# Row prefetch every fourth round with two landing buffers, and zeroing of the sum banks moved from ScalarE to TensorE

A Trainium2 kernel in raw Bass, reviewed for correctness before it was run.

## The reference

~~~python
import numpy as np
import jax
import jax.numpy as jnp
def _softmax(x, axis=-1):
    return jax.nn.softmax(x, axis=axis)
def _gelu(x):
    return jax.nn.gelu(x, approximate=True)
def _silu(x):
    return jax.nn.silu(x)
def _sigmoid(x):
    return jax.nn.sigmoid(x)
def _layernorm(x, axis=-1, eps=1e-05):
    m = jnp.mean(x, axis=axis, keepdims=True)
    v = jnp.var(x, axis=axis, keepdims=True)
    return (x - m) / jnp.sqrt(v + eps)
def _scatter_add(tgt, idx, src, axis=0):
    return tgt.at[idx].add(src)
def _segment_sum(src, seg, n):
    return jax.ops.segment_sum(src, seg, n)
kernel_name = 'mk_gnn_resnorm_d1_gnn_r8_119b18'
def setup_inputs(seed: int=0):
    np.random.seed(seed)
    _w = jnp.asarray
    def _rec_inputs():
        import jax
        import jax.numpy as jnp
        _gk = jax.random.key(seed)
        x = -0.0003713 + 1 * jax.random.normal(jax.random.fold_in(_gk, 1), (12500, 128), jnp.float32)
        _s = jax.random.randint(jax.random.fold_in(_gk, 2), (100000,), 0, 12500, jnp.int32)
        _d = jax.random.randint(jax.random.fold_in(_gk, 3), (100000,), 0, 12500, jnp.int32)
        _loop = jnp.arange(12500, dtype=jnp.int32)
        src = jnp.concatenate([_s, _d, _loop])
        dst = jnp.concatenate([_d, _s, _loop])
        _o = jnp.argsort(dst, stable=True)
        src = src[_o]
        dst = dst[_o]
        edge_type_8 = jax.random.randint(jax.random.fold_in(_gk, 12), (212500,), 0, 8, jnp.int32)
        return (x, src, dst, edge_type_8)
    x, src, dst, edge_type_8 = _rec_inputs()
    def _L0_gnn_setup():
        import jax, jax.numpy as jnp
        import numpy as np
        N_NODES = 12500
        N_EDGES = 75000
        HID = 128
        N_ETYPES = 8
        key = jax.random.key(seed)
        ks = jax.random.split(key, 10)
        s = 1.0 / np.sqrt(HID)
        return {'h': jax.random.normal(ks[0], (N_NODES, HID), dtype=jnp.float32), 'edge_index': jax.random.randint(ks[1], (2, N_EDGES), 0, N_NODES, dtype=jnp.int64), 'edge_type': jax.random.randint(ks[2], (N_EDGES,), 0, N_ETYPES, dtype=jnp.int64), 'message_W': jax.random.uniform(ks[3], (N_ETYPES, HID, HID), jnp.float32, -s, s), 'message_b': jax.random.uniform(ks[4], (N_ETYPES, HID), jnp.float32, -s, s), 'gru_w_ih': jax.random.uniform(ks[5], (3 * HID, HID), jnp.float32, -s, s), 'gru_w_hh': jax.random.uniform(ks[6], (3 * HID, HID), jnp.float32, -s, s), 'gru_b_ih': jax.random.uniform(ks[7], (3 * HID,), jnp.float32, -s, s), 'gru_b_hh': jax.random.uniform(ks[8], (3 * HID,), jnp.float32, -s, s)}
    _L0_gnn_all = _L0_gnn_setup()
    _L0_gnn_in = {k: v for k, v in _L0_gnn_all.items() if k in ('message_W', 'message_b', 'gru_w_ih', 'gru_w_hh', 'gru_b_ih', 'gru_b_hh')}
    del _L0_gnn_all
    return {'x': x, 'src': src, 'dst': dst, 'edge_type_8': edge_type_8, 'L0_gnn_message_W': _L0_gnn_in['message_W'], 'L0_gnn_message_b': _L0_gnn_in['message_b'], 'L0_gnn_gru_w_ih': _L0_gnn_in['gru_w_ih'], 'L0_gnn_gru_w_hh': _L0_gnn_in['gru_w_hh'], 'L0_gnn_gru_b_ih': _L0_gnn_in['gru_b_ih'], 'L0_gnn_gru_b_hh': _L0_gnn_in['gru_b_hh']}
def reference(x, src, dst, edge_type_8, L0_gnn_message_W, L0_gnn_message_b, L0_gnn_gru_w_ih, L0_gnn_gru_w_hh, L0_gnn_gru_b_ih, L0_gnn_gru_b_hh):
    import jax
    import jax.numpy as jnp
    def _L0_gnn_ref(h, edge_index, edge_type, message_W, message_b, gru_w_ih, gru_w_hh, gru_b_ih, gru_b_hh):
        import jax, jax.numpy as jnp
        import numpy as np
        N_NODES = 12500
        N_EDGES = 75000
        HID = 128
        N_ETYPES = 8
        num_nodes = h.shape[0]
        src, dst = (edge_index[0], edge_index[1])
        all_msgs = jnp.einsum('nh,thd->ntd', h, message_W) + message_b
        msg = all_msgs[src, edge_type]
        messages = jax.ops.segment_sum(msg, dst, num_segments=num_nodes)
        gi = messages @ gru_w_ih.T + gru_b_ih
        gh = h @ gru_w_hh.T + gru_b_hh
        i_r, i_z, i_n = jnp.split(gi, 3, axis=-1)
        h_r, h_z, h_n = jnp.split(gh, 3, axis=-1)
        r = jax.nn.sigmoid(i_r + h_r)
        z = jax.nn.sigmoid(i_z + h_z)
        n = jnp.tanh(i_n + r * h_n)
        return (1.0 - z) * n + z * h
    edge_index = jnp.stack([src, dst])
    x = _layernorm(x + _L0_gnn_ref(x, edge_index, edge_type_8, L0_gnn_message_W, L0_gnn_message_b, L0_gnn_gru_w_ih, L0_gnn_gru_w_hh, L0_gnn_gru_b_ih, L0_gnn_gru_b_hh), axis=-1)
    return x
_drawn_inputs = setup_inputs
def setup_inputs(seed=0):
    import zlib
    import numpy as np
    out = dict(_drawn_inputs(seed))
    spreads = {}
    factors = {'L0_gnn_gru_b_ih': 4.308, 'L0_gnn_gru_b_hh': 5.666}
    for name, (base, spread) in spreads.items():
        noise = np.random.default_rng([zlib.crc32(name.encode()), seed]).standard_normal(out[name].shape)
        drawn = base * np.exp(spread * noise) if base else spread * noise
        out[name] = jnp.asarray(drawn.astype(out[name].dtype))
    for name, factor in factors.items():
        out[name] = (out[name] * factor).astype(out[name].dtype)
    return out
~~~

## The kernel before

This version passed the check below.

Parts that the change does not touch are left out, as marked.

~~~python
from contextlib import ExitStack
import concourse.bass as bass
from concourse import mybir
P = 128
F32 = mybir.dt.float32
BF16 = mybir.dt.bfloat16
I32 = mybir.dt.int32
ALU = mybir.AluOpType
ACT = mybir.ActivationFunctionType
AX = mybir.AxisListType.X
EPS = 1e-5
NEWTON = 3
def gnn_kernel(nc, x, src, dst, etype, w_msg, b_msg, w_ih, w_hh, b_ih, b_hh, out):
    ds = bass.ds
    NODES, HID = x.shape
    EDGES = src.shape[0]
    TYPES = w_msg.shape[0]
    NODE_TILES = -(-NODES // P)
    NODE_LAST = NODES - (NODE_TILES - 1) * P
    GATE = 3 * HID
    SPAN = 16
    CODES = SPAN * TYPES
    WINDOW = 64
    LAG = 2
    EARLY = 11
    EARLY_GROUPS = (6, 6, 5)
    EARLY_START = (0, 6, 12)
    EARLY_ROUND = 17
    EARLY_TILES = EARLY * EARLY_ROUND
    EARLY_EDGES = EARLY_TILES * P
    ROW_TILES = 12
    ROW_EDGES = 1625
    ROW_SLOTS = ROW_TILES * P
    ROWS = -(-(EDGES - EARLY_EDGES) // ROW_EDGES)
    ROW_REST = EDGES - EARLY_EDGES - (ROWS - 1) * ROW_EDGES
    PACKED_TILES = ROWS * ROW_TILES
    GROUPS = (6, 5, 5)
    START = (0, 6, 11)
    ROUND = 16
    LAST_TILES = -(-ROW_REST // P)
    USED_TILES = (ROWS - 1) * ROW_TILES + LAST_TILES
    ROUNDS = EARLY + USED_TILES // ROUND
    PACKED_COLS = (ROUNDS - EARLY + 1) * ROUND
    TILES = EARLY_TILES + PACKED_COLS
    LAST = ROUNDS - 1
    COLUMN = EARLY_TILES - EARLY * ROUND
    SPARE_TILE = USED_TILES - 1
    SPARE_COL = EARLY_TILES + SPARE_TILE
    SPARE_SLOT = ROUND
    LAST_WINDOW_TILE = SPARE_TILE - GROUPS[2]
    LAST_ROW, LAST_ROW_SLOT = divmod(LAST_WINDOW_TILE, ROW_TILES)
    assert PACKED_TILES <= PACKED_COLS and SPARE_TILE == (ROUNDS - EARLY) * ROUND and LAST == NODE_TILES - 1 and HID == P
    assert GROUPS[1] < EARLY_GROUPS[1] and SPARE_SLOT < EARLY_ROUND and ROWS == LAST_ROW + 2 and LAST_ROW_SLOT * P >= 512
    LAST_BOUND = -1000.0 * (NODES + LAST_ROW) + LAST * P
    SAMPLE = 16
    FETCH_EVERY = 6
    FETCH_AHEAD, FETCH_BEHIND = 16, 8
    FETCH_ROUNDS = tuple(range(EARLY + FETCH_EVERY, LAST, FETCH_EVERY))
    FETCH_SLOT = (ROUND - 1) % ROW_TILES
    FETCH_STEP = FETCH_EVERY * ROUND // ROW_TILES
    FETCH_TILE = GROUPS[2] - 1
    assert FETCH_EVERY * ROUND % ROW_TILES == 0 and (FETCH_EVERY - 1) * (FETCH_AHEAD + FETCH_BEHIND) + FETCH_BEHIND == P
    REACH = (P + SPAN + SAMPLE) // SAMPLE
    GROUP_REACH = ((EARLY_GROUPS[0] - 1) * P + WINDOW - SPAN + SAMPLE) // SAMPLE
    SAMPLES = ROW_EDGES // SAMPLE + 1
    PART = ROW_EDGES + 2
    WIDE = (SAMPLES - 1 + GROUP_REACH) * SAMPLE + 1
    OVER = WIDE - ROW_EDGES
    LOOPS_MAX = 127
    STAGES = 7
    SRC_BITS, TYPE_BITS, NEXT_BITS = 14, 3, 4
    SHIFT = SRC_BITS + TYPE_BITS + NEXT_BITS
    assert NODES <= 1 << SRC_BITS and LOOPS_MAX < 1 << STAGES and OVER <= ROW_EDGES
    PIECE = ROW_EDGES // 6
    LOOSE = 96
    BLOCKS = -(-EDGES // (P * P))
    EDGE_TILES = -(-EDGES // P)
    FULL = EDGES // P - (BLOCKS - 1) * P
    REST = EDGES % P
    PAD_ROW = NODES + P
    ACC_ROWS = (NODE_TILES + 1) * P
    assert PAD_ROW < ACC_ROWS and NODES + WINDOW <= ACC_ROWS
    LOTS = (0, 36 * P, 57 * P, 78 * P, ACC_ROWS)
    N_MESSAGES_ZERO = 4
    PARTS = 3
    APPLIED = 3 * WINDOW
    TURNED = APPLIED + HID
    TYPE_ROW = 2 * TYPES
    NO_LOOP = float(TYPES)
    acc = nc.dram_tensor("message_rows", (ACC_ROWS, HID), F32, kind="Internal").ap()
    ctx = ExitStack()
    with ctx:
        def sb(name, shape, dt=F32):
            return ctx.enter_context(nc.sbuf_tensor(name, shape, dt))
        def pb(name):
            return ctx.enter_context(nc.psum_tensor(name, [P, 512], F32))
        def sem(name):
            return ctx.enter_context(nc.semaphore(name))
# ... lines 99 to 137 left out
        N_BAD = 20
# ... lines 139 to 157 left out
        w_hh_T = sb("w_hh_T", [P, GATE])
        bi_row = sb("bi_row", [1, GATE])
        bh_row = sb("bh_row", [1, GATE])
        gate_bias = sb("gate_bias", [1, 512])
        bias_rest = sb("bias_rest", [1, 512])
        bias_part = [sb(f"bias_part{n}", [1, 512], BF16) for n in range(PARTS)]
        bias_parts = sb("bias_parts", [P, 512], BF16)
        rows012 = sb("rows012", [P, P], BF16)
        zeros_f = sb("zeros_f", [P, 512])
        messages_T = sb("messages_T", [P, ACC_ROWS])
        rows = sb("rows", [P, EARLY_ROUND, HID])
        rows_second = kinds_T[:, EARLY_TILES:TILES, :].rearrange("p t a -> p (t a)")[:, 0:EARLY_ROUND * HID].rearrange(
            "p (k d) -> p k d", d=HID)
        THIRD = ACC_ROWS - EARLY_ROUND * P
        assert THIRD >= LOTS[3]
        rows_third = messages_T[:, THIRD:ACC_ROWS].rearrange("p (k d) -> p k d", d=HID)
        b_wide = rows_second[:, 0:TYPES, :].rearrange("p t d -> p (t d)")
        node_mask = [sb(f"node_mask{c}", [P, n, WINDOW], BF16) for c, n in enumerate(EARLY_GROUPS)]
        type_mask = [sb(f"type_mask{c}", [P, n, P], BF16) for c, n in enumerate(EARLY_GROUPS)]
        onehot = [sb(f"onehot{c}", [P, n, CODES]) for c, n in enumerate(EARLY_GROUPS)]
        counts = sb("counts", [P, 3, WINDOW])
        loops = sb("loops", [1, P], BF16)
        END_COLS = WINDOW + HID
        last_sums = messages_T[:, 0:TYPES * END_COLS].rearrange("p (t n) -> p t n", t=TYPES)
        last_x_turned = messages_T[:, TYPES * END_COLS:TYPES * END_COLS + P]
        last_x_tile = messages_T[:, TYPES * END_COLS + P:TYPES * END_COLS + P + HID]
        last_messages = messages_T[:, LAST * P:(LAST + 1) * P]
        assert TYPES * END_COLS + P + HID <= (EARLY + 4) * P
        fetch_src = w_ih_rows[:, 0, :].bitcast(I32)
        fetch_index = bias_part[0][0:1, :].bitcast(I32).rearrange("o (s e) -> o s e", e=P)
        def sets(name, cols, dt=F32):
            return [sb(f"{name}{s}", [P, cols], dt) for s in range(2)]
        x_next = sb("x_next", [P, HID])
        x_turned = sb("x_turned", [P, P])
        x_T = sb("x_T", [P, P])
        messages = sb("messages", [P, P])
        x_tile = sets("x_tile", HID)
        out_tile = sets("out_tile", HID)
# ... lines 196 to 209 left out
        G_COLS = BLOCKS * P
# ... lines 211 to 280 left out
        packed_offset_ready = sem("packed_offset_ready")
        offset_spread = sem("offset_spread")
        offset_added = sem("offset_added")
        gathered = [sem(f"gathered{c}") for c in range(3)]
        gathered_ahead = [sem(f"gathered_ahead{c}") for c in range(3)]
        gathered_last = [sem(f"gathered_last{k}") for k in range(ROUND + 1)]
        masks_ready = [sem(f"masks_ready{c}") for c in range(3)]
        onehot_ready = [sem(f"onehot_ready{c}") for c in range(3)]
        tiles_done = [sem(f"tiles_done{c}") for c in range(3)]
        sums_read = [sem(f"sums_read{c}") for c in range(3)]
        sums_copied = [sem(f"sums_copied{c}") for c in range(3)]
        counted = sem("counted")
        counts_read = sem("counts_read")
        counts_copied = sem("counts_copied")
        applied = sem("applied")
        last_applied = sem("last_applied")
        last_tile_ready = sem("last_tile_ready")
        window_added = [sem(f"window_added{c}") for c in range(2)]
        added = sem("added")
# ... lines 300 to 347 left out
        N_FILLED = 3
        ROOT_STEPS = 3 + 2 * NEWTON
        PACK = ("rise", "differ", "first", "keep", "wrong", "worst", "shift", "next", "kinds", "low", "word",
                *(f"{name}{b}" for b in range(STAGES) for name in ("moves", "moved")),
                "src", "type", "next_kind", "shifts", "rel")
        AT = {name: 6 * (n + 1) for n, name in enumerate(PACK)}
        N_CONSTS = 7
        N_ZEROED = 9
        DST_DMAS, ROW_DMAS, N_WEIGHTS = 7, 4, 7
        N_TURNED = 4
        FIELDS = 4
        CHUNKS = ROW_TILES // 4
        FIELD_STEPS = {(EARLY - 3 + n // 6, n // 2 % 3): (n, n + 1) for n in range(0, 12, 2)}
        G_TURNS = [(a, b0, min(4, BLOCKS - b0)) for a in range(3) for b0 in range(0, BLOCKS, 4)]
        offset_lots = [(row, a, min(row.shape[1], SPARE_TILE + 1 - a))
                       for row, a in ((gate_bias, 0), (bias_rest, 512), (bi_row, 1024))]
        assert offset_lots[-1][1] + offset_lots[-1][2] == SPARE_TILE + 1
        def fetches(r):
            return isinstance(r, int) and r in FETCH_ROUNDS
        def load_flag(engine):
            engine.wait_ge(fits_ready, 1)
            return nc.values_load(fits[0:1, 0:1], engines=[engine.engine], min_val=0, max_val=1,
                                  skip_runtime_bounds_check_because="it is a product of comparisons")
# ... lines 371 to 382 left out
        def of(j):
            return int(isinstance(j, int) and j == NODE_TILES - 1)
        def each_round(engine, body, packed_body):
            for r in range(EARLY + 1):
                body(r)
            with engine.Fori(EARLY + 1, LAST) as r:
                packed_body(r)
        def each_node_tile(engine, body):
            body(0)
            with engine.Fori(1, NODE_TILES) as j:
# ... lines 393 to 402 left out
        def rz_done(j):
            alone = NODE_TILES - 2
            return j + 1 + alone if isinstance(j, int) and j >= alone else (j + 1) * 2
        def wait_used(engine, semaphore, count):
            if not (isinstance(count, int) and count == 0):
                engine.wait_ge(semaphore, count)
        @block.sync
        def _(sp):
# ... lines 411 to 448 left out
            sp.wait_ge(zeroed, N_ZEROED)
            sp.dma_start(w_ih_rows[:, :, :], w_ih.rearrange("(a p) h -> p a h", p=P)).then_inc(weights_in, 16)
            sp.dma_start(w_hh_rows[:, :, :], w_hh.rearrange("(a p) h -> p a h", p=P)).then_inc(weights_in, 16)
            sp.dma_start(w_type[:, :, :], w_msg.rearrange("t h d -> h t d")).then_inc(weights_in, 16)
            sp.dma_start(b_type[TYPE_ROW:TYPE_ROW + TYPES, :], b_msg).then_inc(weights_in, 16)
# ... lines 454 to 456 left out
            def load_x(j, n=P):
                wait_used(sp, xt_ready, j)
                sp.dma_start(x_next[0:n, :], x[ds(j * P, n), :]).then_inc(x_in, 16)
            def load_x_tile(j, n=P):
                wait_used(sp, out_ready, j)
                sp.dma_start(x_tile[0][0:n, :], x[ds(j * P, n), :]).then_inc(x_tile_in, 16)
            def load_bias():
                sp.wait_ge(bias_split, 1)
                for n in range(PARTS):
                    sp.dma_start(bias_parts[n:n + 1, :], bias_part[n][0:1, :]).then_inc(bias_in, 16)
            def store_out(j, n=P, s=0):
                sp.wait_ge(out_ready, j + 1)
                sp.dma_start(out[ds(j * P, n), :], out_tile[s][0:n, :]).then_inc(out_stored, 16)
            def load_fetch_index(m):
                row = (m + 1) * FETCH_STEP + 1
                sp.dma_start(fetch_index[0:1, m % 2, :], fetch_src[row:row + 1, :]).then_inc(fetch_index_in[m % 2], 16)
            def round_(r):
                load_x(r)
                store_out(r - LAG - 1)
                load_x_tile(r - LAG)
            flag = load_flag(sp)
            with sp.If(flag):
                last = NODE_TILES - 1
                load_x(0)
                load_x_tile(0)
                sp.dma_start(x_tile[1][0:NODE_LAST, :], x[last * P:NODES, :]).then_inc(last_x_tile_in, 16)
                load_bias()
                load_x(1)
# ... lines 485 to 495 left out
                sp.dma_start(loops_words.rearrange("o (p c) -> o p c", c=WINDOW),
                             zeros_f[0:ACC_ROWS // 2 // WINDOW, 0:WINDOW]).then_inc(loops_zero, 16)
                for r in range(EARLY - 1, EARLY + 1):
                    round_(r)
                sp.wait_ge(fetch_src_ready, 1)
                sp.wait_ge(bias_in, PARTS * 16)
                for m in range(2):
                    load_fetch_index(m)
                for r in range(EARLY + 1, LAST):
                    round_(r)
                    m = (r - EARLY) // FETCH_EVERY + 1
                    if fetches(r - 1) and m < len(FETCH_ROUNDS):
                        sp.wait_ge(tiles_done[2], r)
                        load_fetch_index(m)
                load_x(last, NODE_LAST)
                store_out(last - LAG - 1)
                load_x_tile(last - LAG)
                sp.dma_start(last_x_tile, x[(last - 1) * P:last * P, :]).then_inc(last_x_tile_in, 16)
                store_out(last - LAG)
                store_out(last - 1)
                store_out(last, NODE_LAST, 1)
                sp.wait_ge(out_stored, 16 * NODE_TILES)
            with sp.Else():
# ... lines 519 to 532 left out
                def load_acc(j):
                    wait_used(sp, g_acc_copied, j)
                    sp.dma_start(g_acc[:, :], acc[ds(j * P, P), :]).then_inc(g_acc_in, 16)
                def finish(j, n=P):
                    load_x(j, n)
# ... lines 538 to 547 left out
        def _(pool):
# ... lines 549 to 552 left out
            nc.gpsimd.iota(row_bound[:], pattern=[[4 * P // ROUND, 3]], base=P * (EARLY - LAG + 1),
                           channel_multiplier=ROW_TILES * P // ROUND).then_inc(consts, 1)
            nc.gpsimd.iota(spare_i[:], pattern=[[0, 1]], base=NODES, channel_multiplier=1).then_inc(consts, 1)
            pool.wait_ge(consts, 6)
            nc.gpsimd.affine_select(out=ident[:], in_=ident[:], compare_op=ALU.not_equal, fill=1.0, base=0,
# ... lines 558 to 589 left out
            with pool.If(flag):
# ... lines 591 to 595 left out
                for r in range(EARLY, ROUNDS):
                    gather_packed(r)
                pool.wait_ge(tiles_done[2], FETCH_ROUNDS[-1] + 1)
                gather(rows[:, SPARE_SLOT, :], src_T[:, SPARE_COL:SPARE_COL + 1], gathered_last[SPARE_SLOT])
            with pool.Else():
# ... lines 601 to 618 left out
        def _(act):
# ... lines 620 to 632 left out
            act.wait_ge(src_turned, 2)
            copy(src_T[:, P:EARLY_TILES], agg[0][:, 0:extra]).then_inc(src_ready, 1)
            act.wait_ge(early_type_in, 32)
            copy(type_f[:, 0, :], type_e[:, 0, :])
            copy(type_f[0:extra, 1, :], type_e[0:extra, 1, :]).then_inc(type_f_ready, 1)
            act.wait_ge(turned, 1)
            copy(rel_T[:, 0:EARLY_TILES], agg[1][:, 0:EARLY_TILES]).then_inc(turned_copied, 1)
            act.wait_ge(turned, 2)
            copy(kinds_T[:, 0:EARLY_TILES, 0], agg[2][:, 0:EARLY_TILES]).then_inc(turned_copied, 1)
            act.wait_ge(zeroed, 1)
            act.wait_ge(src_ready, 3)
# ... lines 644 to 646 left out
            def zero_lot(a):
                n = (LOTS[a + 1] - LOTS[a]) // P
                copy(messages_T[:, LOTS[a]:LOTS[a + 1]].rearrange("p (n w) -> p n w", w=P),
                     zeros_f[:, 0:P].unsqueeze(1).broadcast_to([P, n, P])).then_inc(messages_zero, 1)
            for a in range(1, len(LOTS) - 2):
                zero_lot(a)
            act.wait_ge(turned, 3)
            copy(w_ih_T[:, :], gates[:, 0:GATE]).then_inc(turned_copied, 1)
            act.wait_ge(turned, 4)
            copy(w_hh_T[:, :], msg[:, 0:GATE]).then_inc(turned_copied, 1)
            def zero_sums(c):
                return copy(agg[c][:, :], zeros_f[:, :])
            def zero_counts():
                return copy(cnt[:, 0:3 * WINDOW], zeros_f[:, 0:3 * WINDOW])
            def copy_sums(r, c):
                act.wait_ge(tiles_done[c], r + 1)
                wait_used(act, applied, r)
                last_window = isinstance(r, int) and r == LAST and c == 2
                to = last_sums[:, :, 0:WINDOW] if last_window else sums[:, :, c * WINDOW:(c + 1) * WINDOW]
                read = copy(to, agg[c][:, :].rearrange("p (n t) -> p t n", t=TYPES))
                if isinstance(r, int) and r == LAST:
                    read.then_inc(sums_copied[c], 1)
                else:
                    read.then_inc(sums_read[c], 1)
                    act.wait_ge(sums_read[c], r + 1)
                    zero_sums(c).then_inc(sums_copied[c], 1)
            def copy_counts(r):
                act.wait_ge(counted, r + 1)
                wait_used(act, applied, r)
                if since(r, EARLY):
                    act.wait_ge(loops_added, r - (EARLY - 1))
                if since(r, EARLY):
                    copy_turned(r - 1)
                read = copy(counts[:, :, :], cnt[:, 0:3 * WINDOW].rearrange("p (c n) -> p c n", c=3))
                if since(r, EARLY):
                    read.then_inc(counts_copied, 1)
                else:
                    read.then_inc(counts_read, 1)
                    if since(r, 1):
                        copy_turned(r - 1)
# ... lines 687 to 698 left out
            def copy_loops(r):
                act.wait_ge(loops_added, r - (EARLY - 2))
                if since(r, EARLY + 1):
                    act.wait_ge(spread_done, r - EARLY)
                copy(loops[:, :], loops_T[:, ds((r - 1) * P, P)]).then_inc(loops_ready, 1)
            def copy_messages(j, nodes_added):
                act.wait_ge(*nodes_added)
                wait_used(act, gates_ready, j)
                copy(messages[:, :], messages_T[:, ds(j * P, P)]).then_inc(messages_ready, 1)
            def finish_rz(j):
                s = of(j)
# ... lines 710 to 720 left out
                if not s:
                    wait_used(act, h_ready, j)
                nc.scalar.activation(update_room(j)[1][:, :], t_pre[s][:, :], ACT.Tanh).then_inc(n_ready, 1)
            def fields_as_floats(r):
                for n, name in ((0, "src"), (2, "type"), (3, "next_kind")):
                    act.wait_ge(packing, AT[name])
                    copy(part(n).bitcast(F32)[:, 0:ROW_SLOTS], part(n)[:, 0:ROW_SLOTS]).then_inc(fields_ready, 1)
                    if n == 0:
                        act.wait_ge(fields_ready, 1)
                        copy(fetch_src[0:ROWS, :], src_words[:, FETCH_SLOT * P:(FETCH_SLOT + 1) * P]).then_inc(fetch_src_ready, 1)
            def copy_field(n):
                field, chunk = divmod(n, CHUNKS)
                END = EARLY_TILES + PACKED_TILES
                act.wait_ge(fields_turned, n + 1)
                to = (src_T[:, EARLY_TILES:END], rel_T[:, EARLY_TILES:END],
                      kinds_T[:, EARLY_TILES:END, 0], kinds_T[:, EARLY_TILES:END, 1])[field]
                copy(to.rearrange("p (r k) -> p k r", k=ROW_TILES)[:, 4 * chunk:4 * chunk + 4, :],
                     turn[:, 0:4 * ROWS].rearrange("p (k r) -> p k r", k=4)).then_inc(fields_copied, 1)
            def round_(r):
# ... lines 740 to 751 left out
                    copy_sums(r, c)
                    for n in FIELD_STEPS.get((r, c), ()) if isinstance(r, int) else ():
                        copy_field(n)
                    if c == 0 and since(r, EARLY):
                        copy_loops(r)
                    if c == 1 and since(r, LAG) and not since(r, EARLY + 1):
                        copy_messages(r - LAG, (added, r))
            def fetch_rows(r, behind):
                m, step = divmod(r - EARLY - 1, FETCH_EVERY)
                if m >= len(FETCH_ROUNDS) or behind and fetches(r):
                    return
                a = step * (FETCH_AHEAD + FETCH_BEHIND) + behind * FETCH_AHEAD
                n = min(FETCH_BEHIND if behind else FETCH_AHEAD, P - a)
                if step == 0 and not behind:
                    act.wait_ge(fetch_index_in[m % 2], (m // 2 + 1) * 16)
                _, numbers = nc.values_load_multi_w_load_instructions(
                    fetch_index[0:1, m % 2, a:a + n], engines=[act.engine], min_val=0, max_val=NODES - 1,
                    skip_runtime_bounds_check_because="row numbers, as the gathers take them")
                for p, number in enumerate(numbers, a):
                    act.dma_start(rows[p:p + 1, SPARE_SLOT, :], x[ds(number, 1), :]).then_inc(fetched[m % 2], 16)
            def packed_round(r):
                finish_rz(r - LAG - 1)
                copy_x_T(r - LAG)
                finish_n(r - LAG - 1)
                fetch_rows(r, 0)
                for c in range(3):
                    act.wait_ge(tiles_done[c], r + 1)
                    if c == 0:
                        copy_counts(r)
# ... lines 781 to 814 left out
            with act.Else():
                zero_lot(len(LOTS) - 2)
                for n, (a, b0, nb) in enumerate(G_TURNS):
# ... lines 818 to 821 left out
                    copy((g_src_T, g_type_T, g_dst_T)[a][:, b0 * P:(b0 + nb) * P],
                         agg[n % 3][:, 0:nb * P]).then_inc(g_turned_copied, 1)
                with act.Fori(0, EDGE_TILES) as i:
                    act.wait_ge(g_xt_ready, i + 1)
                    copy(g_rows_T[:, :], agg[0][:, 0:P]).then_inc(g_xt_copied, 1)
                    act.wait_ge(g_sum_ready, i + 1)
                    copy(g_sum[:, :], msg[:, 0:HID]).then_inc(g_sum_copied, 1)
                with act.Fori(0, NODE_TILES) as j:
                    act.wait_ge(g_acc_turned, j + 1)
                    copy(messages_T[:, ds(j * P, P)], agg[0][:, 0:P]).then_inc(g_acc_copied, 1)
                def finish(j):
                    act.wait_ge(xt_ready, j + 1)
# ... lines 834 to 840 left out
        def _(dve):
            steps = [0]
            def step(ins):
                steps[0] += 1
                ins.then_inc(prep, 1)
# ... lines 846 to 856 left out
            def pack_slots(name, make):
                pack(name, make, ROW_SLOTS, ROW_SLOTS // 6)
            nc.vector.memset(work[LOOSE:ROWS, ROW_REST:WIDE], NODES).then_inc(filled, 1)
            for values in (src_row, type_row):
                nc.vector.memset(values[LOOSE:ROWS, ROW_REST:PART], 0).then_inc(filled, 1)
            nc.vector.memset(zeros_f[:], 0.0).then_inc(zeroed, 1)
            nc.vector.memset(kinds_T[:, 0:EARLY_TILES, 1], float(TYPES)).then_inc(zeroed, 1)
            nc.vector.memset(kinds_T[:, EARLY_TILES + PACKED_TILES:TILES, :], float(TYPES))
# ... lines 865 to 1035 left out
            def make_messages(j, due):
# ... lines 1037 to 1039 left out
                nc.vector.tensor_tensor(messages[:, :], messages_T[:, ds(j * P, P)], msg[:, APPLIED:TURNED],
                                        ALU.add).then_inc(messages_ready, 1)
            def newton_start(j, step):
                s = of(j)
                if step == 0:
# ... lines 1045 to 1048 left out
                return nc.vector.tensor_scalar(rstd[s][:, :].bitcast(I32), half_bits[s][:, :], -1.0,
                                               float(0x5F3759DF - (1 << 22) - (1 << 31)), ALU.mult, ALU.add)
            def newton_step(j, step):
                s = of(j)
                if step == 0:
# ... lines 1054 to 1159 left out
            def number_packed():
# ... lines 1161 to 1177 left out
                for row, a, n in offset_lots:
                    nc.vector.tensor_copy(row[0:1, 0:n], offset_packed[0:1, a:a + n]).then_inc(packed_offset_ready, 1)
                dve.wait_ge(packed_code_ready, 1)
                for lot, (_, a, n) in enumerate(offset_lots):
                    cols = slice(EARLY_TILES + a, EARLY_TILES + a + n)
                    dve.wait_ge(offset_spread, lot + 1)
                    nc.vector.tensor_tensor(rel_T[:, cols], rel_T[:, cols], turn[:, 0:n], ALU.add).then_inc(offset_added, 1)
                dve.wait_ge(offset_added, len(offset_lots))
            def mark_last_tile():
                cols, k = slice(SPARE_COL, SPARE_COL + 1), GROUPS[1]
# ... lines 1188 to 1300 left out
            with dve.Else():
                dve.wait_ge(type_in, ROW_DMAS * 16)
                for a, value in enumerate((0, 0, PAD_ROW)):
                    if a > 0:
                        dve.wait_ge(g_turned_copied, a * (len(G_TURNS) // 3))
                    nc.vector.memset(g_raw[:, BLOCKS - 1, :], value).then_inc(g_pad, 1)
                for c in range(2):
# ... lines 1308 to 1310 left out
                dve.wait_ge(codes_ready, 1)
                dve.wait_ge(g_turned_copied, len(G_TURNS))
                STEPS = 6 + TYPES
                with dve.Fori(0, EDGE_TILES) as i:
# ... lines 1315 to 1319 left out
                    dve.wait_ge(g_added, (i + 1) * 16)
                    nc.vector.tensor_copy(g_idx[:, :], g_src_T[:, ds(i, 1)]).then_inc(g_idx_ready, 1)
                    g(nc.vector.tensor_copy(g_col[:, :], g_dst_T[:, ds(i, 1)]))
                    nc.vector.tensor_copy(g_wide[:, :], g_col[:, 0:1].broadcast_to([P, P])).then_inc(g_wide_ready, 1)
# ... lines 1324 to 1348 left out
        def _(pe):
# ... lines 1350 to 1356 left out
            pe.wait_ge(src_f_ready, 2)
            nc.tensor.transpose(agg[0][:, 0:extra], src_f[0:extra, 1, :], ident[0:extra, 0:extra]).then_inc(src_turned, 1)
            pe.wait_ge(rel_ready, 1)
            turn_early(agg[1], rel_f, turned)
            pe.wait_ge(type_f_ready, 1)
            turn_early(agg[2], type_f, turned)
            pe.wait_ge(bad_ready, 1)
            nc.tensor.matmul(cnt[:, 0:N_BAD], ones[:, :], bad[:, :], start=True, stop=True).then_inc(bad_summed, 1)
            pe.wait_ge(weights_in, N_WEIGHTS * 16)
            for bank, w, places in ((gates, w_ih_rows, (1, 2, 0)), (msg, w_hh_rows, (0, 1, 2))):
# ... lines 1367 to 1405 left out
                                                    node_mask[c][:, k, :], start=k == 0, stop=True, skip_group_check=True)
                if isinstance(r, int) and r == LAST:
                    pe.wait_ge(last_tile_ready, 2)
                    last = nc.tensor.matmul(cnt[:, 2 * WINDOW:3 * WINDOW], type_mask[1][:, GROUPS[1], :],
                                            node_mask[1][:, GROUPS[1], :], start=False, stop=True, skip_group_check=True)
                last.then_inc(counted, 1)
            def landed(r, c):
                if r < EARLY:
                    return max(1, r - 1) * EARLY_GROUPS[c]
                left_out = (r - EARLY) // FETCH_EVERY if c == 2 else 0
                return (EARLY - 2) * EARLY_GROUPS[c] + (r - EARLY + 1) * GROUPS[c] - left_out
            def sum_tiles(r, c, offs):
                _, n, start = groups(r)[c]
                if r > 0:
                    pe.wait_ge(sums_copied[c], r)
                pe.wait_ge(onehot_ready[c], r + 1)
                ahead = isinstance(r, int) and r in (1, 2)
                place = (rows, rows_second, rows_third)[r] if ahead else rows
                if ahead:
                    pe.wait_ge(gathered_ahead[c], r * n * 16)
                elif r < LAST:
                    pe.wait_ge(gathered[c], landed(r, c) * 16)
                for k in range(n):
                    if r == LAST:
                        pe.wait_ge(gathered_last[start + k], 16)
                    slot = start + k
                    if fetches(r) and c == 2 and k == FETCH_TILE:
                        m, slot = (r - EARLY) // FETCH_EVERY - 1, SPARE_SLOT
                        pe.wait_ge(fetched[m % 2], (m // 2 + 1) * P * 16)
                    last = nc.tensor.matmul(agg[c][:, ds(offs[c][k] * TYPES, CODES)],
                                            place[:, slot, :],
                                            onehot[c][:, k, :], start=False, stop=True, skip_group_check=True)
                if isinstance(r, int) and r == LAST and c == 2:
                    pe.wait_ge(last_tile_ready, 3)
                    pe.wait_ge(gathered_last[SPARE_SLOT], 16)
                    last = nc.tensor.matmul(agg[2][:, ds(offs[3][0] * TYPES, CODES)], rows[:, SPARE_SLOT, :],
                                            onehot[1][:, GROUPS[1], :], start=False, stop=True, skip_group_check=True)
                last.then_inc(tiles_done[c], 1)
            def wait_loops(r):
                pe.wait_ge(loop_x_ready, r - (EARLY - 1))
                if since(r, EARLY + 1):
                    pe.wait_ge(messages_ready, r - 1)
            def apply_weights(r):
                loops_too = since(r, EARLY)
                pe.wait_ge(sums_copied[2], r + 1)
                if r < EARLY or r == LAST - 1:
                    pe.wait_ge(counts_copied, r + 1)
# ... lines 1453 to 1460 left out
                nc.tensor.matmul(msg[:, 0:APPLIED], b_type[:, :], counts[:, :, :].rearrange("p c n -> p (c n)"),
                                 start=False, stop=True, skip_group_check=True).then_inc(applied, 1)
            def turn_x(j):
                pe.wait_ge(x_in, (j + 1) * 16)
                pe.wait_ge(counts_copied, j + 1)
                nc.tensor.transpose(xt, x_next[:, :], ident[:, :]).then_inc(xt_ready, 1)
            def spread_loops(r):
                pe.wait_ge(loops_ready, r - (EARLY - 1))
                if isinstance(r, int) and r == EARLY:
                    pe.wait_ge(codes_ready, 2)
                    pe.wait_ge(offset_added, len(offset_lots))
                    pe.wait_ge(fields_copied, FIELDS * CHUNKS)
                elif r >= LAST:
                    pe.wait_ge(loop_x_ready, r - EARLY)
                nc.tensor.matmul(turn[:, 0:P], spread[:, :], loops[:, :], start=True, stop=True).then_inc(spread_done, 1)
            def gates_from_x(j):
                bank, x_lhs = gates_of(j), x_T[:, :]
# ... lines 1478 to 1489 left out
            def gates_from_messages(j):
                pe.wait_ge(messages_ready, j + 1)
                value = last_messages if isinstance(j, int) and j == LAST else messages[:, :]
                nc.tensor.matmul(gates_of(j)[:, 0:GATE], value, w_ih_T[:, :], start=False, stop=True).then_inc(gates_ready, 1)
            def make_gates(j):
                gates_from_x(j)
# ... lines 1496 to 1508 left out
            def spread_offsets():
                for lot, (row, _, n) in enumerate(offset_lots):
                    pe.wait_ge(packed_offset_ready, 5 + lot)
                    wait_used(pe, offset_added, lot)
                    nc.tensor.matmul(turn[:, 0:n], ones[0:1, :], row[0:1, 0:n], start=True, stop=True).then_inc(offset_spread, 1)
            def packed_round(r):
                offs = offsets(r)
# ... lines 1516 to 1541 left out
            def last_round():
# ... lines 1543 to 1555 left out
                for c in range(2):
                    pe.wait_ge(sums_copied[c], r + 1)
                pe.wait_ge(added, r)
                pe.wait_ge(loop_x_ready, r - (EARLY - 1))
# ... lines 1560 to 1563 left out
                nc.tensor.matmul(msg[:, 0:2 * WINDOW], b_type[:, :], counts[:, 0:2, :].rearrange("p c n -> p (c n)"),
                                 start=False, stop=True, skip_group_check=True).then_inc(applied, 1)
                sum_tiles(r, 2, offs)
                gates_from_x(r - 1)
                gates_from_messages(r - 1)
                pe.wait_ge(sums_copied[2], r + 1)
                pe.wait_ge(loop_x_ready, r + 1 - (EARLY - 1))
                for t in range(TYPES):
                    nc.tensor.matmul(agg[1][:, 0:END_COLS], w_type[:, t, :], last_sums[:, t, :], start=t == 0, stop=False,
                                     skip_group_check=True)
                nc.tensor.matmul(agg[1][:, 0:WINDOW], b_type[:, :], counts[:, 2, :], start=False, stop=True,
                                 skip_group_check=True).then_inc(last_applied, 1)
                gates_from_x(r)
                gates_from_messages(r)
# ... lines 1578 to 1584 left out
            with pe.Else():
                for n, (a, b0, nb) in enumerate(G_TURNS):
# ... lines 1587 to 1593 left out
                    last.then_inc(g_turned, 1)
                pe.wait_ge(g_turned_copied, len(G_TURNS))
                pe.wait_ge(g_bias_in, 16)
                with pe.Fori(0, EDGE_TILES) as i:
                    pe.wait_ge(g_wide_ready, i + 1)
                    nc.tensor.transpose(agg[1][:, 0:P], g_wide[:, :], ident[:, :])
                    pe.wait_ge(g_gathered, (i + 1) * 16)
                    nc.tensor.transpose(agg[0][:, 0:P], g_rows[:, :], ident[:, :]).then_inc(g_xt_ready, 1)
                    pe.wait_ge(g_xt_copied, i + 1)
                    for h, bank in enumerate((agg[2], cnt)):
# ... lines 1604 to 1609 left out
                    pe.wait_ge(g_msg_ready, i + 1)
                    nc.tensor.matmul(msg[:, 0:HID], g_same[:, :], g_msg[:, :], start=True, stop=True).then_inc(g_sum_ready, 1)
                def turn_acc(j):
                    pe.wait_ge(g_acc_in, (j + 1) * 16)
                    wait_used(pe, g_acc_copied, j)
                    nc.tensor.transpose(agg[0][:, 0:P], g_acc[:, :], ident[:, :]).then_inc(g_acc_turned, 1)
                each_node_tile(pe, turn_acc)
                pe.wait_ge(g_acc_copied, NODE_TILES)
# ... lines 1618 to 1623 left out
_INS = ['x', 'src', 'dst', 'edge_type_8', 'L0_gnn_message_W', 'L0_gnn_message_b', 'L0_gnn_gru_w_ih',
        'L0_gnn_gru_w_hh', 'L0_gnn_gru_b_ih', 'L0_gnn_gru_b_hh']
def kernel(**inputs):
# ... lines 1627 to 1632 left out
    for name in _INS:
        a = _np.ascontiguousarray(inputs[name])
        arrays[f"in_{name}_dram"] = a
        args.append(nc.dram_tensor(f"in_{name}_dram", a.shape, _mybir.dt.from_np(a.dtype), kind="ExternalInput").ap())
    args.append(nc.dram_tensor("out_dram", arrays["in_x_dram"].shape, _mybir.dt.float32, kind="ExternalOutput").ap())
# ... lines 1638 to 1641 left out
~~~

## The change

The change moves more row fetching off the Pool gathers. Every fourth packed round, rather than every sixth, the last tile of group 2 comes from ScalarE-issued row DMAs, in even lots of 16, landing alternately in the spare slot of `rows` and in the finished `w_hh_rows`. The row numbers now come from three slots per packed row, kept in the whole of `w_ih_rows`. It also takes the per-round zeroing of the three `agg` banks off ScalarE: a one-row bf16 matmul of zeros with `start=True` clears each bank before its sums begin.

~~~diff
--- before.py
+++ after.py
@@ -52,15 +52,17 @@
     assert PACKED_TILES <= PACKED_COLS and SPARE_TILE == (ROUNDS - EARLY) * ROUND and LAST == NODE_TILES - 1 and HID == P
     assert GROUPS[1] < EARLY_GROUPS[1] and SPARE_SLOT < EARLY_ROUND and ROWS == LAST_ROW + 2 and LAST_ROW_SLOT * P >= 512
     LAST_BOUND = -1000.0 * (NODES + LAST_ROW) + LAST * P
     SAMPLE = 16
-    FETCH_EVERY = 6
-    FETCH_AHEAD, FETCH_BEHIND = 16, 8
-    FETCH_ROUNDS = tuple(range(EARLY + FETCH_EVERY, LAST, FETCH_EVERY))
-    FETCH_SLOT = (ROUND - 1) % ROW_TILES
-    FETCH_STEP = FETCH_EVERY * ROUND // ROW_TILES
+    FETCH_EVERY = 4
+    FETCH_LOT = 16
+    FETCH_ROUNDS = tuple(range(EARLY + 1 + FETCH_EVERY, LAST, FETCH_EVERY))
+    FETCH_PLACES = tuple(divmod((r - EARLY) * ROUND + ROUND - 1, ROW_TILES) for r in FETCH_ROUNDS)
+    FETCH_SLOTS = 3
     FETCH_TILE = GROUPS[2] - 1
-    assert FETCH_EVERY * ROUND % ROW_TILES == 0 and (FETCH_EVERY - 1) * (FETCH_AHEAD + FETCH_BEHIND) + FETCH_BEHIND == P
+    FETCH_FIRST = min(slot for _, slot in FETCH_PLACES)
+    assert FETCH_EVERY * 2 * FETCH_LOT == P
+    assert all((slot - FETCH_FIRST) % FETCH_EVERY == 0 for _, slot in FETCH_PLACES) and FETCH_SLOTS * FETCH_EVERY == ROW_TILES
     REACH = (P + SPAN + SAMPLE) // SAMPLE
     GROUP_REACH = ((EARLY_GROUPS[0] - 1) * P + WINDOW - SPAN + SAMPLE) // SAMPLE
     SAMPLES = ROW_EDGES // SAMPLE + 1
     PART = ROW_EDGES + 2
@@ -163,8 +165,9 @@
         bias_part = [sb(f"bias_part{n}", [1, 512], BF16) for n in range(PARTS)]
         bias_parts = sb("bias_parts", [P, 512], BF16)
         rows012 = sb("rows012", [P, P], BF16)
         zeros_f = sb("zeros_f", [P, 512])
+        zeros_b = zeros_f[:, :].bitcast(BF16)
         messages_T = sb("messages_T", [P, ACC_ROWS])
         rows = sb("rows", [P, EARLY_ROUND, HID])
         rows_second = kinds_T[:, EARLY_TILES:TILES, :].rearrange("p t a -> p (t a)")[:, 0:EARLY_ROUND * HID].rearrange(
             "p (k d) -> p k d", d=HID)
@@ -182,9 +185,10 @@
         last_x_turned = messages_T[:, TYPES * END_COLS:TYPES * END_COLS + P]
         last_x_tile = messages_T[:, TYPES * END_COLS + P:TYPES * END_COLS + P + HID]
         last_messages = messages_T[:, LAST * P:(LAST + 1) * P]
         assert TYPES * END_COLS + P + HID <= (EARLY + 4) * P
-        fetch_src = w_ih_rows[:, 0, :].bitcast(I32)
+        fetch_src = w_ih_rows[:, :, :].rearrange("p a e -> p (a e)").bitcast(I32).rearrange("p (a e) -> p a e", e=P)
+        fetch_rooms = (rows[:, SPARE_SLOT, :], w_hh_rows[:, 0, :])
         fetch_index = bias_part[0][0:1, :].bitcast(I32).rearrange("o (s e) -> o s e", e=P)
         def sets(name, cols, dt=F32):
             return [sb(f"{name}{s}", [P, cols], dt) for s in range(2)]
         x_next = sb("x_next", [P, HID])
@@ -286,9 +290,8 @@
         gathered_last = [sem(f"gathered_last{k}") for k in range(ROUND + 1)]
         masks_ready = [sem(f"masks_ready{c}") for c in range(3)]
         onehot_ready = [sem(f"onehot_ready{c}") for c in range(3)]
         tiles_done = [sem(f"tiles_done{c}") for c in range(3)]
-        sums_read = [sem(f"sums_read{c}") for c in range(3)]
         sums_copied = [sem(f"sums_copied{c}") for c in range(3)]
         counted = sem("counted")
         counts_read = sem("counts_read")
         counts_copied = sem("counts_copied")
@@ -467,10 +470,10 @@
             def store_out(j, n=P, s=0):
                 sp.wait_ge(out_ready, j + 1)
                 sp.dma_start(out[ds(j * P, n), :], out_tile[s][0:n, :]).then_inc(out_stored, 16)
             def load_fetch_index(m):
-                row = (m + 1) * FETCH_STEP + 1
-                sp.dma_start(fetch_index[0:1, m % 2, :], fetch_src[row:row + 1, :]).then_inc(fetch_index_in[m % 2], 16)
+                row, slot = FETCH_PLACES[m]
+                sp.dma_start(fetch_index[0:1, m % 2, :], fetch_src[row:row + 1, (slot - FETCH_FIRST) // FETCH_EVERY, :]).then_inc(fetch_index_in[m % 2], 16)
             def round_(r):
                 load_x(r)
                 store_out(r - LAG - 1)
                 load_x_tile(r - LAG)
@@ -502,9 +505,9 @@
                 for m in range(2):
                     load_fetch_index(m)
                 for r in range(EARLY + 1, LAST):
                     round_(r)
-                    m = (r - EARLY) // FETCH_EVERY + 1
+                    m = (r - EARLY - 2) // FETCH_EVERY + 1
                     if fetches(r - 1) and m < len(FETCH_ROUNDS):
                         sp.wait_ge(tiles_done[2], r)
                         load_fetch_index(m)
                 load_x(last, NODE_LAST)
@@ -653,24 +656,17 @@
             act.wait_ge(turned, 3)
             copy(w_ih_T[:, :], gates[:, 0:GATE]).then_inc(turned_copied, 1)
             act.wait_ge(turned, 4)
             copy(w_hh_T[:, :], msg[:, 0:GATE]).then_inc(turned_copied, 1)
-            def zero_sums(c):
-                return copy(agg[c][:, :], zeros_f[:, :])
             def zero_counts():
                 return copy(cnt[:, 0:3 * WINDOW], zeros_f[:, 0:3 * WINDOW])
             def copy_sums(r, c):
                 act.wait_ge(tiles_done[c], r + 1)
                 wait_used(act, applied, r)
                 last_window = isinstance(r, int) and r == LAST and c == 2
                 to = last_sums[:, :, 0:WINDOW] if last_window else sums[:, :, c * WINDOW:(c + 1) * WINDOW]
                 read = copy(to, agg[c][:, :].rearrange("p (n t) -> p t n", t=TYPES))
-                if isinstance(r, int) and r == LAST:
-                    read.then_inc(sums_copied[c], 1)
-                else:
-                    read.then_inc(sums_read[c], 1)
-                    act.wait_ge(sums_read[c], r + 1)
-                    zero_sums(c).then_inc(sums_copied[c], 1)
+                read.then_inc(sums_copied[c], 1)
             def copy_counts(r):
                 act.wait_ge(counted, r + 1)
                 wait_used(act, applied, r)
                 if since(r, EARLY):
@@ -726,9 +722,10 @@
                     act.wait_ge(packing, AT[name])
                     copy(part(n).bitcast(F32)[:, 0:ROW_SLOTS], part(n)[:, 0:ROW_SLOTS]).then_inc(fields_ready, 1)
                     if n == 0:
                         act.wait_ge(fields_ready, 1)
-                        copy(fetch_src[0:ROWS, :], src_words[:, FETCH_SLOT * P:(FETCH_SLOT + 1) * P]).then_inc(fetch_src_ready, 1)
+                        slots = src_words[:, 0:ROW_SLOTS].rearrange("r (a k e) -> r a k e", k=FETCH_EVERY, e=P)
+                        copy(fetch_src[0:ROWS, :, :], slots[:, :, FETCH_FIRST, :]).then_inc(fetch_src_ready, 1)
             def copy_field(n):
                 field, chunk = divmod(n, CHUNKS)
                 END = EARLY_TILES + PACKED_TILES
                 act.wait_ge(fields_turned, n + 1)
@@ -757,19 +754,18 @@
                     if c == 1 and since(r, LAG) and not since(r, EARLY + 1):
                         copy_messages(r - LAG, (added, r))
             def fetch_rows(r, behind):
                 m, step = divmod(r - EARLY - 1, FETCH_EVERY)
-                if m >= len(FETCH_ROUNDS) or behind and fetches(r):
+                if m >= len(FETCH_ROUNDS):
                     return
-                a = step * (FETCH_AHEAD + FETCH_BEHIND) + behind * FETCH_AHEAD
-                n = min(FETCH_BEHIND if behind else FETCH_AHEAD, P - a)
-                if step == 0 and not behind:
+                a = (2 * step + behind) * FETCH_LOT
+                if a == 0:
                     act.wait_ge(fetch_index_in[m % 2], (m // 2 + 1) * 16)
                 _, numbers = nc.values_load_multi_w_load_instructions(
-                    fetch_index[0:1, m % 2, a:a + n], engines=[act.engine], min_val=0, max_val=NODES - 1,
+                    fetch_index[0:1, m % 2, a:a + FETCH_LOT], engines=[act.engine], min_val=0, max_val=NODES - 1,
                     skip_runtime_bounds_check_because="row numbers, as the gathers take them")
                 for p, number in enumerate(numbers, a):
-                    act.dma_start(rows[p:p + 1, SPARE_SLOT, :], x[ds(number, 1), :]).then_inc(fetched[m % 2], 16)
+                    act.dma_start(fetch_rooms[m % 2][p:p + 1, :], x[ds(number, 1), :]).then_inc(fetched[m % 2], 16)
             def packed_round(r):
                 finish_rz(r - LAG - 1)
                 copy_x_T(r - LAG)
                 finish_n(r - LAG - 1)
@@ -1411,14 +1407,15 @@
                 last.then_inc(counted, 1)
             def landed(r, c):
                 if r < EARLY:
                     return max(1, r - 1) * EARLY_GROUPS[c]
-                left_out = (r - EARLY) // FETCH_EVERY if c == 2 else 0
+                left_out = (r - EARLY - 1) // FETCH_EVERY if c == 2 else 0
                 return (EARLY - 2) * EARLY_GROUPS[c] + (r - EARLY + 1) * GROUPS[c] - left_out
             def sum_tiles(r, c, offs):
                 _, n, start = groups(r)[c]
                 if r > 0:
                     pe.wait_ge(sums_copied[c], r)
+                    nc.tensor.matmul(agg[c][:, :], zeros_b[0:1, 0:P], zeros_b[0:1, 0:512], start=True, stop=True)
                 pe.wait_ge(onehot_ready[c], r + 1)
                 ahead = isinstance(r, int) and r in (1, 2)
                 place = (rows, rows_second, rows_third)[r] if ahead else rows
                 if ahead:
@@ -1427,14 +1424,15 @@
                     pe.wait_ge(gathered[c], landed(r, c) * 16)
                 for k in range(n):
                     if r == LAST:
                         pe.wait_ge(gathered_last[start + k], 16)
-                    slot = start + k
+                    tile_rows = place[:, start + k, :]
                     if fetches(r) and c == 2 and k == FETCH_TILE:
-                        m, slot = (r - EARLY) // FETCH_EVERY - 1, SPARE_SLOT
+                        m = (r - EARLY - 1) // FETCH_EVERY - 1
+                        tile_rows = fetch_rooms[m % 2]
                         pe.wait_ge(fetched[m % 2], (m // 2 + 1) * P * 16)
                     last = nc.tensor.matmul(agg[c][:, ds(offs[c][k] * TYPES, CODES)],
-                                            place[:, slot, :],
+                                            tile_rows,
                                             onehot[c][:, k, :], start=False, stop=True, skip_group_check=True)
                 if isinstance(r, int) and r == LAST and c == 2:
                     pe.wait_ge(last_tile_ready, 3)
                     pe.wait_ge(gathered_last[SPARE_SLOT], 16)
~~~

## The check

The check is the build for the chip, then a run in the instruction-level simulator with its race detector on. The run must end, and the outputs must be finite and agree with the reference within bounds. The ways it can end:

A. it passes
B. a data race: two accesses to the same memory (SBUF, PSUM or DRAM) that nothing orders, a PSUM bank conflict among them
C. a semaphore race: a wait that different increments can meet, or an increment or clear that is not ordered with a wait and can change what the wait sees
D. deadlock or hang: instructions wait on each other for ever, whether the build finds the cycle, the simulator stops, or the run times out
E. NaN or inf turns up in an output or on the way
F. wrong values: finite, but they differ from the reference by more than the check allows
G. a read of memory that was never written or still holds another tile's data, or an access out of bounds
H. the build refuses the kernel: no space, an operand or instruction that the hardware rules do not allow, or a check of the builder such as low-precision accumulation
I. the chip stops the program with an error

## The review, before the run

Sizes: EARLY = 11, ROUNDS = 98, LAST = 97, ROUND = 16, GROUPS = (6, 5, 5), EARLY_GROUPS = (6, 6, 5). FETCH_ROUNDS is now 16, 20, …, 96, which is 21 fetches.

**Fetch places.** Round 16 gives tile 95, so (7, 11). Round 20 gives (13, 3), round 24 gives (18, 7), and the slots then repeat. FETCH_FIRST is 3 and both assertions hold. `slots[:, :, FETCH_FIRST, :]` picks slots 3, 7 and 11, matching `(slot - FETCH_FIRST) // FETCH_EVERY`. Safe.

**Fetch numbering.** ScalarE fetches m = 0 in rounds 12–15, and TensorE uses it in round 16 with `m = (r - EARLY - 1) // FETCH_EVERY - 1` = 0. Round 96 uses m = 20, fetched in 92–95. In round 96 `fetch_rows` gets m = 21 and returns. Safe.

**Landing buffers.** Room 0 is read in round 16 and refilled from round 20, after ScalarE has waited on `tiles_done[2]` for round 16. Room 1 is `w_hh_rows[:, 0, :]`, whose transposes end before `act.wait_ge(turned, 4)`. The Pool's last gather into SPARE_SLOT waits for `FETCH_ROUNDS[-1] + 1` = 97, after room 0's last use. Safe.

**Index loads.** m = 2 is loaded at r = 17 after `tiles_done[2]` reaches 17, so all of m = 0's numbers have been read. Counts match `(m // 2 + 1) * 16`. `fetched` peaks at 11·2048 = 22528. Safe.

**`fetch_src` over all of `w_ih_rows`.** ScalarE passed `turned` ≥ 3 before writing it. Safe.

**Bank zeroing.** The zero matmul follows `pe.wait_ge(sums_copied[c], r)`, so ScalarE's read of the bank is over. K = 1, M = 128, N = 512 fills exactly one bank. The PSUM page of the Trainium skill says a starting matmul clears the written-bits of the bank and overwrites, so later `start=False` matmuls add onto zeros. `zeros_f` is ordered before TensorE through ScalarE's wait on `zeroed`. Dropping `sums_read` leaves `sums_copied[2]` to cover the copies of groups 0 and 1. The code already relies on in-order ScalarE completion, as with `type_f_ready`. Hidden lines could still call the removed `zero_sums`; a small risk.

**Gather counts: the place that deserves the least trust.** `landed` gives TensorE its threshold on `gathered[c]`, and its term became:

`left_out = (r - EARLY - 1) // FETCH_EVERY if c == 2 else 0`

- r = 12–15: 0. r = 16: 1. r = 20: 2. All correct.
- r = 11: the guard is `if r < EARLY`, so round 11 reaches this line. (11 − 11 − 1) // 4 is −1 // 4, and Python floors that to −1. The old expression gave 0 // 6 = 0.

So `landed(11, 2)` = 9·5 + 1·5 − (−1) = 51, and TensorE waits for `gathered[2]` ≥ 816. The gathers counted for group 2 through round 11 are rounds 0 and 3–10 at five each (rounds 1 and 2 use `gathered_ahead`), plus five in round 11. That is 50, or 800.

The 51st increment could only come from round 12's first group 2 gather. It writes `rows` slot 11 (START[2] = 11), which round 11's group 2 matmuls still have to read. The gather must therefore wait for round 11's `tiles_done[2]`, or the previous version would have raced. That increment sits on the last matmul behind TensorE's unmet wait. TensorE waits for Pool and Pool for TensorE. ScalarE then stops at `act.wait_ge(tiles_done[c], r + 1)`, and the other engines follow.

Groups 0 and 1 have `left_out` 0. Nothing clamps the −1, and round 11 takes the ordinary path: `ahead` is false and `r < LAST`. The stall comes before any fetched row is used.

Chances: A 3%, B 2%, C 2%, D 89%, E 0.5%, F 1%, G 0.5%, H 2%, I 0%.

Forecast: D

## The result

The version deadlocked.

~~~text
DeadlockException: Deadlock detected!
simulate(): machine quiescent with 9 timeline(s) still parked — deadlock:
  core 0 I-1496: parked on SemWait { wait: SyncWait { sync_type: semaphore, id: 181, ant_name: Some("tiles_done2"), wait_mode: sem_ge_imm, wait_value: Some(12), wait_reg: None }, receive_overhead_ns: 8 }
  core 0 I-166: parked on SemWait { wait: SyncWait { sync_type: semaphore, id: 203, ant_name: Some("xt_ready"), wait_mode: sem_ge_imm, wait_value: Some(12), wait_reg: None }, receive_overhead_ns: 0 }
  core 0 I-33797: parked on DeviceAcquire { device: Engine { engine: PE, component: WAIT_STAGE }, role: OTHER, parts: DeviceParts { mask: 65535, mode: 0 } }
  core 0 I-33797: parked on SemWait { wait: SyncWait { sync_type: semaphore, id: 152, ant_name: Some("gathered2"), wait_mode: sem_ge_imm, wait_value: Some(816), wait_reg: None }, receive_overhead_ns: 29 }
  core 0 I-52365: parked on SemWait { wait: SyncWait { sync_type: semaphore, id: 181, ant_name: Some("tiles_done2"), wait_mode: sem_ge_reg, wait_value: None, wait_reg: Some("DVE_DVE_each_round_fori_29493_i_snap_29496") }, receive_overhead_ns: 11 }
  core 0 I-52789: parked on DeviceAcquire { device: Engine { engine: PE, component: WAIT_STAGE }, role: OTHER, parts: DeviceParts { mask: 65535, mode: 0 } }
  core 0 I-6188: parked on SemWait { wait: SyncWait { sync_type: semaphore, id: 181, ant_name: Some("tiles_done2"), wait_mode: sem_ge_imm, wait_value: Some(12), wait_reg: None }, receive_overhead_ns: 4 }
  Core 0: PE waits for PL, PL waits for PE.
  The program has branches, so an instruction said to be still to come may never run.
  Core 0: PE is stuck at I-33797 (Matmult, kernel.py:1433): gathered2 (Sem152) is 800 and must be >= 816. PL I-1497 (DMACopy, kernel.py:565) would add 16, but comes 1 instruction after I-1496, where PL is stuck; 403 more instructions would add to it.
  Core 0: PL is stuck at I-1496 (RegisterMove, just before kernel.py:565): tiles_done2 (Sem181) is 11 and must be >= 12. PE I-33825 (Matmult, kernel.py:1433) would add 1, but comes 8 instructions after I-33797, where PE is stuck; 86 more instructions would add to it.
  Core 0: DVE is stuck at I-52365 (FusedRegOps, just before kernel.py:989): tiles_done2 (Sem181) is 11 and must be >= 12. PE I-33825 (Matmult, kernel.py:1433) would add 1, but comes 8 instructions after I-33797, where PE is stuck; 86 more instructions would add to it.
[cut]
~~~

## The repair

A later version passed the same check. Against the failing version:

~~~diff
--- before.py
+++ after.py
@@ -1402,19 +1402,19 @@
                                                     node_mask[c][:, k, :], start=k == 0, stop=True, skip_group_check=True)
                 if isinstance(r, int) and r == LAST:
                     pe.wait_ge(last_tile_ready, 2)
                     last = nc.tensor.matmul(cnt[:, 2 * WINDOW:3 * WINDOW], type_mask[1][:, GROUPS[1], :],
                                             node_mask[1][:, GROUPS[1], :], start=False, stop=True, skip_group_check=True)
                 last.then_inc(counted, 1)
             def landed(r, c):
                 if r < EARLY:
                     return max(1, r - 1) * EARLY_GROUPS[c]
-                left_out = (r - EARLY - 1) // FETCH_EVERY if c == 2 else 0
+                left_out = max(0, r - EARLY - 1) // FETCH_EVERY if c == 2 else 0
                 return (EARLY - 2) * EARLY_GROUPS[c] + (r - EARLY + 1) * GROUPS[c] - left_out
             def sum_tiles(r, c, offs):
                 _, n, start = groups(r)[c]
                 if r > 0:
                     pe.wait_ge(sums_copied[c], r)
                     nc.tensor.matmul(agg[c][:, :], zeros_b[0:1, 0:P], zeros_b[0:1, 0:512], start=True, stop=True)
                 pe.wait_ge(onehot_ready[c], r + 1)
                 ahead = isinstance(r, int) and r in (1, 2)
                 place = (rows, rows_second, rows_third)[r] if ahead else rows
~~~

## Why

The fault is one expression in `landed`, which gives TensorE its threshold on `gathered[c]`:

`left_out = (r - EARLY - 1) // FETCH_EVERY if c == 2 else 0`

`EARLY` is 11, and the guard above it is `if r < EARLY`, so round 11 is the first to reach this line. There the term is (11 − 11 − 1) // 4 = −1 // 4. Python's floor division gives −1, and subtracting it adds a tile.

The next line then returns 9·5 + 1·5 + 1 = 51 for group 2. The wait `pe.wait_ge(gathered[c], landed(r, c) * 16)` becomes 816. Group 2 gathers counted through round 11 are rounds 0 and 3 to 10 at five each, plus five for round 11: 50 tiles, or 800. The message says the same: "gathered2 (Sem152) is 800 and must be >= 816".

**Order in the code.** In TensorE's stream the waiting matmul I-33797 comes first. I-33825, which adds to `tiles_done2`, comes 8 instructions after it. In Pool's stream the wait at I-1496 comes first, and the gather I-1497 comes 1 instruction after it.

Pool waits at I-1496 for `tiles_done2` to reach 12, and the value is 11. Each round adds 1, so 11 means that rounds 0 to 10 are done, and 12 needs round 11. Only I-33825 can supply that, and it sits behind I-33797. I-33797 needs one more gather, and the next is I-1497, behind I-1496. So TensorE waits for Pool and Pool waits for TensorE.

**The tool's remaining counts fix the round.**
- I-33825 plus "86 more" makes 87 increments of `tiles_done2`, which is rounds 11 to 97.
- I-1497 plus "403 more" makes 404 increments of `gathered2`. Rounds 12 to 96 hold 85·5 = 425 group 2 tiles, and 21 of them are fetched by ScalarE, which leaves 404.
- So I-33825 closes round 11, and every group 2 gather counted on `gathered2` from round 12 on was still to come.

VectorE is held up by the same cycle: the tool shows it waiting for `tiles_done2` to reach 12.

The old form, `(r - EARLY) // FETCH_EVERY`, gave 0 at round 11. The new first fetch round is `EARLY + 1 + FETCH_EVERY`, so the expression had to move by one, and that pushed its first value below zero.

**The repair.** It changes one line: `max(0, r - EARLY - 1) // FETCH_EVERY`. At round 11 the term is 0 and the threshold is 50·16 = 800, which the issued gathers reach. From round 12 on the argument is not negative, so no other threshold changes. This is a cure: the wait now asks for the tiles that round 11 reads, and no ordering is dropped.

The zero matmul, the removal of `sums_read`, the two landing rooms and the enlarged `fetch_src` have nothing to do with the deadlock. They are untouched by the repair, and the later version passed with them.

The lines of Pool's `gather_packed` are not printed. Its wait is known from the message, not from the code shown.

## On a chip

The fault would hang a chip too, because the only increments that could raise `gathered2` past 800 come after a Pool wait that itself needs TensorE to go on. This rests on the order in the two instruction streams that the tool reports, and on the page "Debugging Trainium Hangs" of the Trainium skill, which lists an unsatisfiable set of semaphore waits as a cause of kernel hangs; a run on a chip is not shown.

## The review in hindsight

The review named the fault and the right letter. The deciding step was to evaluate `left_out` at the first round that reaches it, not only at the fetch rounds: "(11 − 11 − 1) // 4 is −1 // 4, and Python floors that to −1". It then set both numbers side by side, a threshold of 816 against 800 issued, and these are the two numbers in the tool's message.

The second step was to ask whether the 51st gather could come early and hide the error. Pool's own wait was not printed, so the review reasoned from slot reuse: round 12's first group 2 gather writes `rows` slot 11, which round 11 still has to read, "or the previous version would have raced". The tool confirmed it, with Pool stuck on `tiles_done2` at 12 just before that gather.

The parts it closed as safe (the zero matmul, the landing rooms, the index loads, the fetch numbering) all stayed as they were in the version that passed.

## What to carry to other kernels

When a wait threshold is computed from a loop index, evaluate it at the first trip that reaches the formula as well as at the trips the change aims at. If a phase shift puts a subtraction inside a floor division, a negative argument gives −1 or less in Python, and one extra count can be enough for a deadlock. Compare the threshold with the increments issued by then, and ask whether the next producer itself waits for the consumer.
